# A change to a kernel

A Trainium2 kernel in raw Bass. Each change is traced through the code before it is run; then its result is given, and at the end why.

## The inputs

From the reference program:

~~~python
kernel_name = 'mk_recurrent_d2_jaxref_r8_56ee85'
~~~

The reference program's inputs, by name, type and shape:

~~~text
L0_attn_x: float32 [4, 1024, 128]
L0_attn_Wq: float32 [128, 128]
L0_attn_Wk: float32 [128, 128]
L0_attn_Wv: float32 [128, 128]
L0_attn_Wproj: float32 [128, 128]
L0_attn_lq1: float32 [8]
L0_attn_lk1: float32 [8]
L0_attn_lq2: float32 [8]
L0_attn_lk2: float32 [8]
L0_ffn_w_gate: float32 [352, 128]
L0_ffn_w_up: float32 [352, 128]
L0_ffn_w_down: float32 [128, 352]
L1_attn_Wq: float32 [128, 128]
L1_attn_Wk: float32 [128, 128]
L1_attn_Wv: float32 [128, 128]
L1_attn_Wo: float32 [128, 128]
L1_attn_norm_const: float32 [1, 16, 1, 1]
L1_ffn_wg: float32 [8, 128]
L1_ffn_w1: float32 [8, 256, 128]
L1_ffn_w3: float32 [8, 256, 128]
L1_ffn_w2: float32 [8, 128, 256]
~~~

## The kernel

This version passes the check below. Parts that the changes do not touch are left out, as marked.

~~~python
import math
from contextlib import ExitStack, contextmanager
import numpy as np
import concourse.bass as bass
from concourse import mybir
F32 = mybir.dt.float32
F16 = mybir.dt.float16
U32 = mybir.dt.uint32
ALU = mybir.AluOpType
ACT = mybir.ActivationFunctionType
AX = mybir.AxisListType
ds = bass.ds
P = 128
BATCH, T, C = 4, 1024, 128
TILES = BATCH * T // P
GT = 4
GROUPS = TILES // GT
GN = GT * P
HEADS0 = 8
SUB = 2 * HEADS0
HD = 8
QUADS = 4
# ... lines 23 to 25 left out
QC = 512
NQC = T // QC
INNER = 352
BLK = 16
ICH = [(0, 128), (128, 128), (256, 96)]
HEADS1 = 16
EXPERTS, EI = 8, 256
TB = T // P
FIRST = BATCH - 1
# ... lines 35 to 37 left out
ROW = C + 1
BODY = 6
TRIO = BODY // 2
BODIES = -(-((BATCH * 2 * T + EXPERTS * (P - 1)) // P) // BODY)
CROSS = BODIES // 2
LIST = CROSS * BODY
PARTS_OF = 3 * EXPERTS
SOON = 3
# ... lines 46 to 48 left out
LAMBDA_INIT = 0.8 - 0.6 * math.exp(-0.3 * 4)
# ... lines 50 to 56 left out
def bcast(ap, axis, n):
    wide = ap.unsqueeze(axis)
    shape = list(wide.shape)
    shape[axis] = n
    return wide.broadcast_to(shape)
def once(eng, sem, count):
# ... lines 63 to 70 stand in the diff
        def bank(name, banks=1, dt=F32):
            return ctx.enter_context(nc.psum_tensor(f"{label}_{name}", [P, banks * (512 if dt == F32 else 1024)], dt))[:, :]
        def sem(name):
            sems.append(nc.alloc_semaphore(name=f"{label}_{name}"))
            return sems[-1]
        yield sb, bank, sem
        nc.clear_and_free_semaphores(sems)
        nc.all_engine_barrier()
def load_x(eng, io, m, b, start=0, end=KB):
    src = io["L0_attn_x"].rearrange("b (t p) c -> b p t c", p=P)[b]
    dst = m.x[:, b * T:(b + 1) * T].rearrange("p (t c) -> p t c", c=C)
    return eng.dma_start(dst[:, start:end], src[:, start:end])
def project_phase(nc, io, m):
    with phase(nc, "project") as (sb, bank, sem), ExitStack() as ctx:
# ... lines 85 to 93 left out
        rot = [sb(f"rotated_{n}", GT * SUB * HD) for n in "qk"]
        parts = [[sb(f"parts_{n}{i}", GT * SUB * RB, F16) for n in "qk"] for i in range(2)]
        ps_xt = bank("ps_xt")
        ps_qkv = bank("ps_qkv", 4)
        ps_turn = [bank(f"ps_turn{i}", 1, F16) for i in range(2)]
        FP4 = 6 * P + INNER
        fp4_power, fp4_ratio = sb("fp4_power", FP4), sb("fp4_ratio", FP4)
# ... lines 101 to 107 stand in the diff
            "const_made", "ident_made", "eps_made", "v_summed", "v_centred"))
        v_sum = sb("value_weight_sum", HEADS0)
        jobs = []
        for gu in range(2):
# ... lines 112 to 118 stand in the diff
        squared = sem("squared")
# ... lines 120 to 126 stand in the diff
        qk_psum = qkv4[:, :, 0:2 * C].rearrange("p t (h d) -> p t h d", d=HD)
        part = [[x.rearrange("p (h s d) -> p h s d", s=4, d=HD) for x in pair] for pair in parts]
# ... lines 129 to 134 left out
        def run(eng, body, after=lambda u: None):
            def turn(u, odd, inner=False):
                body(*[(u + d, (odd + d) % 2) if inner or 0 <= u + d < GROUPS else None for d in (2, 1, 0, -1)])
            for u in range(-2, 1):
                turn(u, u % 2)
                after(u)
            with eng.Fori(0, GROUPS // 2 - 2) as it:
                turn(2 * it + 1, 1, True)
                turn(2 * it + 2, 0, True)
# ... lines 144 to 149 stand in the diff
            def body(a, b, c, d):
# ... lines 151 to 173 left out
                if c:
# ... lines 175 to 177 left out
                    cs = qcos.rearrange("p (t w h s d) -> p t w h s d", t=GT, w=2, s=2, d=HD // 2)
                    sn = qsin.rearrange("p (t w h s d) -> p t w h s d", t=GT, w=2, s=2, d=HD // 2)
# ... lines 180 to 187 stand in the diff
                    nc.vector.reciprocal(rstd, sdev).then_inc(rstd_made, 1)
# ... lines 189 to 217 left out
            def round_weights(start, end):
                for n in range(start, end):
# ... lines 220 to 233 stand in the diff
                    dve.wait_ge(ident_made, 1)
                    nc.vector.tensor_copy(m.ident16, m.ident).then_inc(ident_made, 1)
# ... lines 236 to 245 stand in the diff
            nc.vector.memset(m.eps_rms, RMS_EPS)
# ... lines 247 to 271 left out
        def _(pool):
# ... lines 273 to 287 left out
            nc.gpsimd.affine_select(out=heads, in_=heads, compare_op=ALU.is_ge, fill=0.0, base=0,
                                    pattern=[[-HD, HEADS1], [0, HD]], channel_multiplier=1).then_inc(const_made, 1)
            pool.wait_ge(const_made, 3)
            nc.gpsimd.affine_select(out=heads, in_=heads, compare_op=ALU.is_ge, fill=0.0, base=HD - 1,
                                    pattern=[[HD, HEADS1], [0, HD]], channel_multiplier=-1)
            run(pool, body)
# ... lines 294 to 304 stand in the diff
                    act.wait_ge(mom_made, g + 1)
                    nc.scalar.activation(sdev, moments.rearrange("p (t k) -> p t k", k=2)[:, :, 1], ACT.Sqrt,
                                         bias=m.eps_ln[:, 0:1]).then_inc(sdev_made, 1)
                if b:
                    g, odd = b
                    for h in range(2):
# ... lines 311 to 315 left out
                        nc.scalar.activation(dst[:, odd * GT + h * GT // 2:odd * GT + (h + 1) * GT // 2],
                                             qkv4[:, tiles, 2 * C:3 * C].rearrange("p t (w d) -> p t w d", d=C // PAIRS),
# ... lines 318 to 324 stand in the diff
                    act.wait_ge(summed, g + 1)
# ... lines 326 to 332 stand in the diff
                if a:
                    g, odd = a
                    act.wait_ge(x_turned, g + 1)
                    nc.scalar.activation(xn_t[odd], ps_xt, ACT.Copy).then_inc(xt_kept, 1)
                if d:
                    for q in range(2, QUADS):
                        keep(d, q)
# ... lines 340 to 347 stand in the diff
                for _ in range(n):
                    nc.tensor.matmul(ps_w[:, 0:P], m.ident, m.ident, start=True, stop=True)
# ... lines 350 to 361 left out
            def body(a, b, c, d):
# ... lines 363 to 381 left out
                if a:
# ... lines 383 to 386 left out
                    once(pe, xt_kept, g)
# ... lines 388 to 412 stand in the diff
        def seg(j, at=0):
            off = max(0, j * P - qc * QC)
            return j, off, at, QC - off
        first = qc * QC // P
# ... lines 417 to 419 left out
UNITS = chunk_units()
# ... lines 421 to 424 left out
    amax, scale, inverse, power = buf
# ... lines 426 to 428 left out
        return nc.vector.tensor_reduce(amax, blocks, AX.X, ALU.max, apply_absolute_value=True).then_inc(steps[0], 1)
# ... lines 430 to 447 left out
def attention_phase(nc, io, m):
    with phase(nc, "attend") as (sb, bank, sem), ExitStack() as ctx:
        ITER = BATCH * QUADS // 2
# ... lines 451 to 455 left out
        qk_slot = [sb(f"qk_slot{i}", 2 * T, F16) for i in range(2)]
        v_slot = [sb(f"v_slot{i}", KB * QUADS * RB) for i in range(2)]
        prob = [sb(f"prob{i}", 2 * QC) for i in range(PROBS)]
        NOB = QC // RB
# ... lines 460 to 466 left out
        ty = sb("down_tanh", P)
        AO, NH = 2 * KB * RB, 2 * KB * RB // (2 * HD)
        head_sq = sb("head_square", AO)
# ... lines 470 to 478 stand in the diff
        v_blank, v_staged = sem("v_blank"), [sem(f"v_staged{i}") for i in range(2)]
        s_made, exp_made = ([[sem(f"{n}{k}_{p}") for p in range(2)] for k in range(NU)] for n in ("s_made", "exp_made"))
# ... lines 481 to 489 left out
        hq_made, h_turned, h_kept, down_made, ty_made, g_made = (
            sem(n) for n in ("hq_made", "h_turned", "h_kept", "down_made", "ty_made", "g_made"))
# ... lines 492 to 507 left out
        def run(eng, place):
            def body(it, first=False):
                for n in range(TICKS):
                    place(it, n)
                    if not first and n + TICKS <= LATE:
                        place(it - 1, n + TICKS)
            body(0, True)
            with eng.Fori(1, ITER - 1) as it:
                body(it)
            body(ITER - 1)
            for n in range(TICKS, LATE + 1):
                place(ITER - 1, n)
        block = ctx.enter_context(nc.Block())
# ... lines 521 to 541 stand in the diff
            def stage_v(it, slot):
                src = m.v[:, ds(it * AO, AO)].rearrange("p (j h d) -> p j h d", h=QUADS, d=2 * HD)
# ... lines 544 to 564 left out
            def quad(it, slot, last=False, heads_of=None):
                for u, (qc, segs) in enumerate(UNITS):
                    k = slot * NU + u
# ... lines 568 to 574 stand in the diff
                    if segs[0][0] * P >= qc * QC:
# ... lines 576 to 593 left out
        def _(act):
# ... lines 595 to 605 left out
            def place(it, n):
                k, tick = divmod(n, 4)
                if (i := at_tile(n, GATE, 0)) is not None:
                    act.wait_ge(gate_made, 4 * it + i + 1)
                    nc.scalar.activation(th, buffer("gate", i)[:, 0:INNER], ACT.Tanh, scale=0.5).then_inc(th_made, 1)
                if k < STEPS and tick in (1, 3):
                    exp(it, k, tick // 2)
# ... lines 613 to 623 stand in the diff
            def divide_o(it, slot, qc):
                maps = o_t[qc].rearrange("p (c d) -> p c d", d=RB)
                dve.wait_ge(o_kept[qc], 2 * it + slot + 1)
                nc.vector.reciprocal(rden, maps[:, :, 2 * HD]).then_inc(den_made[qc], 1)
# ... lines 628 to 639 left out
            def place(it, n):
# ... lines 641 to 652 left out
                    nc.vector.scalar_tensor_tensor(out=h, in0=th, scalar=1.0, in1=buffer("gate", i)[:, 0:INNER], op0=ALU.add,
                                                   op1=ALU.mult).then_inc(u_made, 1)
# ... lines 655 to 657 left out
                    nc.vector.tensor_tensor(h, h, buffer("gate", i)[:, QC:QC + INNER], ALU.mult).then_inc(h_made, 1)
# ... lines 659 to 680 left out
                if n == LATE:
# ... lines 682 to 700 stand in the diff
# ... lines 701 to 722 left out
# ... lines 723 to 737 stand in the diff
                qc, segs = UNITS[u]
# ... lines 739 to 755 left out
            def gate(it, i):
                pe.wait_ge(xt_kept, it + 1)
                wait_free(it, "gate", i)
                nc.tensor.matmul(buffer("gate", i)[:, 0:INNER], xq_t[:, i * P:(i + 1) * P], m.gu_w[:, 0:INNER], start=True,
                                 stop=True).then_inc(gate_made, 1)
            def up(it, i):
                nc.tensor.matmul(buffer("gate", i)[:, QC:QC + INNER], xq_t[:, i * P:(i + 1) * P], m.gu_w[:, INNER:2 * INNER],
                                 start=True, stop=True).then_inc(up_made, 1)
# ... lines 764 to 802 left out
    src = m.slots.rearrange("(n p) c -> n p c", p=P)[ds(place, 1)].rearrange("a p c -> (a p) c")
    return sp.dma_start(m.x_pairs[s // TRIO][:, s % TRIO * ROW:(s % TRIO + 1) * ROW], src)
def scatter_rows(pool, m, rows, scattered):
    for t, c in rows:
        u, j = divmod(t, TB)
        pool.indirect_dma_start(m.slots, bass.IndirectOffsetOnAxis(m.slot_index[u][c][:, j:j + 1], 0),
                                m.rows[c][:, t * ROW:(t + 1) * ROW], None).then_inc(scattered, 16)
def linear_phase(nc, io, m):
    with phase(nc, "linear") as (sb, bank, sem), ExitStack() as ctx:
        HT = 2
        PARTS = TB // HT
        NH = TB * HEADS0
        hdev, hrstd = sb("head_dev", BATCH * NH), sb("head_rstd", BATCH * NH)
        y, y_t = sb("head_normed", T), sb("head_turned", T)
        NOB = T // RB
        prod = sb("gated", T)
# ... lines 819 to 822 left out
        qk = sb("qk1", TB * 2 * C)
# ... lines 824 to 831 left out
        before, earlier = sb("tokens_before", P), sb("parts_before", PARTS_OF * PARTS_OF)
# ... lines 833 to 841 left out
        after = sb("next_expert", BODIES, U32)
# ... lines 843 to 846 left out
        y_turned, proj_made, gated, x1_made = (sem(n) for n in ("y_turned", "proj_made", "gated", "x1_made"))
        stat_made, mom_made, sdev_made, rstd_made, shift_made = (sem(n) for n in (
# ... lines 849 to 855 stand in the diff
# ... lines 856 to 859 left out
        qkv_made, qk_squared, v_kept, nsum_made, nroot_made, nrec_made, qk_normed = (
            [sem(f"{n}{i}") for i in range(PARTS)] for n in (
                "qkv_made", "qk_squared", "v_kept", "nsum_made", "nroot_made", "nrec_made", "qk_normed"))
# ... lines 863 to 873 left out
        def run(eng, turn):
            for u in range(BATCH):
                turn(u, heads=u + 2 < BATCH, tokens=u + 1 < BATCH, result=u >= 1)
# ... lines 877 to 914 left out
            def gate(u):
                dve.wait_ge(proj_made, u + 1)
                nc.vector.scalar_tensor_tensor(out=prod, in0=ps_f, scalar=0.25, in1=batch(m.g0, u), op0=ALU.mult,
                                               op1=ALU.mult).then_inc(gated, 1)
                dve.wait_ge(gated, u + 1)
                nc.vector.tensor_tensor(batch(m.x, u), batch(m.x, u), prod, ALU.add).then_inc(x1_made, 1)
# ... lines 921 to 1107 left out
            spell_bodies()
# ... lines 1109 to 1115 stand in the diff
                pairs = [(u * TB + j, c) for j in range(TB) for c in range(2)]
# ... lines 1117 to 1141 left out
            pool.wait_ge(row_marked, 2)
            run(pool, turn)
# ... lines 1144 to 1152 stand in the diff
                act.wait_ge(mom_made, u + 1)
# ... lines 1154 to 1191 left out
            def turn(u, heads=True, tokens=True, result=True):
# ... lines 1193 to 1209 left out
                if tokens:
# ... lines 1211 to 1216 stand in the diff
            def project(u):
# ... lines 1218 to 1303 left out
                turn_q(u)
# ... lines 1305 to 1317 stand in the diff
        act_e, act_t = [sb(f"hidden{i}", EI) for i in range(3)], [sb(f"hidden_t{i}", EI) for i in range(2)]
        y_out = [sb(f"y_out{i}", TRIO * P) for i in range(2)]
# ... lines 1320 to 1330 stand in the diff
                "x_turned", "xt_kept", "h_made", "th_made", "silu_made", "a_made", "a_turned", "at_kept", "y_made", "y_kept"))
        goal_kept, goal_set, y_sent = ([sem(f"{n}{i}") for i in range(2)] for n in ("goal_kept", "goal_set", "y_sent"))
        y_loaded, weighed, summed, ty_made, gated, scaled, res_made, stored = (
            [sem(f"{n}{k}") for k in range(LINE)] for n in (
                "y_loaded", "weighed", "summed", "ty_made", "gated", "scaled", "res_made", "stored"))
        send_go = sem("send_go")
        y_v = m.outputs[SPARE:SPARE + 2 * BATCH * T].rearrange("(n p) c -> p n c", p=P)
        out_v = out.rearrange("b (t p) c -> p (b t) c", p=P)
        by_tile = lambda x: x.rearrange("p (t c) -> p t c", c=C)
        x_tile = lambda s: x_in[s // TRIO][:, s % TRIO * ROW:s % TRIO * ROW + C]
        choice = lambda k, w: y_in[k % LINE].rearrange("p (t w c) -> p t w c", w=2, c=C)[:, :, w]
        tile = lambda x, k, j: x[k % LINE][:, j * P:(j + 1) * P]
        tokens = lambda x, k: x[:, k * TT * P:(k + 1) * TT * P]
        def run(eng, pairs, rest):
            pairs(0, first=True)
            with eng.Fori(1, BODIES - AMID) as b:
                pairs(b)
            for n in range(AMID):
                b = BODIES - AMID + n
                pairs(b, last=b == BODIES - 1, part=n)
            rest(BODIES - 1)
        def hand_at(part, s, late):
            k, rest = divmod(BODY * part + s - late, 2) if part is not None else (-1, 0)
            return k if rest == 0 and 0 <= k < 2 * AMID else None
        ends = range(2 * AMID, HANDS)
        block = ctx.enter_context(nc.Block())
        @block.sync
        def _(sp):
            def load_next(b, wait_rows=False):
                for i in range(2):
# ... lines 1361 to 1367 stand in the diff
                once(sp, summed[k % LINE], k // LINE)
# ... lines 1369 to 1375 stand in the diff
                load_next(b)
# ... lines 1377 to 1382 left out
                load_y(k)
# ... lines 1384 to 1394 stand in the diff
            for k in range(LINE):
                sp.wait_ge(y_loaded[k], 16 * HANDS // LINE)
                sp.wait_ge(stored[k], 16 * HANDS // LINE)
        @block.gpsimd
        def _(pool):
            def send(b, i):
# ... lines 1401 to 1403 left out
                nc.gpsimd.tensor_copy(goal_now[i], goal[:, ds(BODY * b + TRIO * i, TRIO)]).then_inc(goal_set[i], 1)
                pool.wait_ge(goal_set[i], b + 1)
                for j in range(TRIO):
                    pool.wait_ge(y_kept[TRIO * i + j], b + 1)
# ... lines 1408 to 1439 stand in the diff
                c = s % 3
# ... lines 1441 to 1455 left out
            def weighted_sum(k):
                dve.wait_ge(y_loaded[k % LINE], 16 * (k // LINE + 1))
                dve.wait_ge(weighed[k % LINE], k // LINE + 1)
                for j in range(TT):
                    ins = nc.vector.scalar_tensor_tensor(out=tile(y_sum, k, j), in0=choice(k, 1)[:, j],
                                                         scalar=w_2[:, k * TT + j:k * TT + j + 1], in1=choice(k, 0)[:, j],
                                                         op0=ALU.mult, op1=ALU.add)
                ins.then_inc(summed[k % LINE], 1)
            def finish(k):
                dve.wait_ge(ty_made[k % LINE], k // LINE + 1)
# ... lines 1466 to 1474 stand in the diff
                        keep_goal(b, s // TRIO)
# ... lines 1476 to 1478 left out
                    elif not first:
# ... lines 1480 to 1502 stand in the diff
        def _(act):
            def keep_x(b, s):
                act.wait_ge(x_turned[s], b + 1)
                nc.scalar.activation(x_t[s % 3], ps_x[s % 2][:, 0:P], ACT.Copy).then_inc(xt_kept[s], 1)
            def keep_a(b, s):
# ... lines 1508 to 1514 stand in the diff
                    ins = nc.scalar.activation(choice(k, 0)[:, j], choice(k, 0)[:, j], ACT.Copy, scale=w_1[:, t:t + 1])
                ins.then_inc(weighed[k % LINE], 1)
            def gate(k):
                act.wait_ge(summed[k % LINE], k // LINE + 1)
                nc.scalar.activation(ty[k % LINE], y_sum[k % LINE], ACT.Tanh, scale=0.25).then_inc(ty_made[k % LINE], 1)
            def pairs(b, first=False, last=False, part=None):
                for s in range(SB):
# ... lines 1522 to 1533 left out
                    if (k := hand_at(part, s, 4)) is not None:
                        gate(k)
# ... lines 1536 to 1547 stand in the diff
# ... lines 1548 to 1618 left out
def build(nc, io, out):
    with ExitStack() as ctx:
        def sb(name, cols, dt=F32, ctx=ctx):
            return ctx.enter_context(nc.sbuf_tensor(name, [P, cols], dt))[:, :]
        m = Memory()
        m.slots = nc.dram_tensor("slots", (PLACES * P, ROW), F32, kind="Internal").ap()
# ... lines 1625 to 1628 left out
        m.ident, m.block_mask = sb("ident", P), sb("block_mask", P)
        m.eps_ln, m.eps_rms, m.eps_head = sb("eps_ln", 1), sb("eps_rms", 1), sb("eps_head", 1)
        with ExitStack() as layer0:
            m.gu_w, m.down_w = sb("gate_up_w", 2 * INNER, F32, layer0), sb("down_w", 3 * P, F32, layer0)
# ... lines 1633 to 1650 stand in the diff
# ... lines 1651 to 1667 left out
def kernel(**inputs):
# ... lines 1669 to 1679 left out
    for name, a in arrays.items():
        io[name] = nc.dram_tensor(name, a.shape, F32, kind="ExternalInput").ap()
# ... lines 1682 to 1684 left out
~~~

## The check

Each version is built for the chip and then run in the instruction-level simulator with its race detector on. The run must end, and the outputs must be finite and agree with the reference within bounds. A version can fail by a data race, a semaphore race, a deadlock, NaN or inf, wrong values, a read of memory that it has not written, or a refusal by the build. The simulator fills memory that was never written with NaN and refuses most reads of bytes that still belong to an earlier tile.

## Change 1, to the kernel above

~~~diff
--- before.py
+++ after.py
@@ -63,8 +63,8 @@
     if not (isinstance(count, int) and count <= 0):
         eng.wait_ge(sem, count)
 @contextmanager
-def phase(nc, label):
-    sems = []
+def phase(nc, label, carried=()):
+    sems = list(carried)
     with ExitStack() as ctx:
         def sb(name, cols, dt=F32):
             return ctx.enter_context(nc.sbuf_tensor(f"{label}_{name}", [P, cols], dt))[:, :]
@@ -101,7 +101,7 @@
         fp4_amax, fp4_scale, fp4_inverse = (sb(f"fp4_{n}", FP4 // BLK) for n in ("amax", "scale", "inverse"))
         ps_w = bank("ps_w")
         fp4_step = [sem(f"fp4_step{i}") for i in range(8)]
-        w_turned, w_kept = sem("w_turned"), sem("w_kept")
+        w_turned, w_kept = sem("w_turned"), [sem(f"w_kept{j}") for j in range(3)]
         x_in, fp4_in = [sem(f"x_in{b}") for b in range(1, BATCH)], sem("fp4_in")
         x_first, att_in, rope_in, small_in = [sem(f"x_first{i}") for i in range(2)], sem("att_in"), sem("rope_in"), sem("small_in")
         const_made, ident_made, eps_made, v_summed, v_centred = (sem(n) for n in (
@@ -112,7 +112,10 @@
             jobs.append([(fp4_ratio[0:r, (3 * gu + i) * P:(3 * gu + i + 1) * P], r, P) for i, (_, r) in enumerate(ICH)])
         jobs.append([(fp4_ratio[:, 6 * P + s:6 * P + s + r], P, r) for s, r in ICH])
         w_dst = [m.gu_w[:, 0:INNER], m.gu_w[:, INNER:2 * INNER]]
-        W_TURNS = [GROUPS - 3, GROUPS - 2, GROUPS - 1]
+        ps_of = [ps_w, ps_xt, ps_w]
+        lam_prod, lam_sum = sb("lam_prod", 2 * HD), sb("lam_sum", 2)
+        norm_exp, norm_sig = sb("norm_exp", HEADS1), sb("norm_sig", HEADS1)
+        norm_raised, norm_step, lam_step = sem("norm_raised"), sem("norm_step"), sem("lam_step")
         normed, x_turned, xt_kept = sem("normed"), sem("x_turned"), sem("xt_kept")
         xn_saved = [sem(f"xn_saved{i}") for i in range(2)]
         stat_made, mom_made, sdev_made, rstd_made = (sem(n) for n in ("stat_made", "mom_made", "sdev_made", "rstd_made"))
@@ -120,7 +123,8 @@
         qkv_made, v_kept, half_normed = ([sem(f"{n}{h}") for h in range(2)] for n in ("qkv_made", "v_kept", "half_normed"))
         summed, rooted, rrms_made = (sem(n) for n in ("summed", "rooted", "rrms_made"))
         turned = sem("turned")
-        rotated, q_high, k_high, q_low, k_low = (sem(n) for n in ("rotated", "q_high", "k_high", "q_low", "k_low"))
+        rotated = [sem(f"rotated_{n}") for n in "qk"]
+        q_high, k_high, q_low, k_low = (sem(n) for n in ("q_high", "k_high", "q_low", "k_low"))
         qk_turned = [sem(f"qk_turned{i}") for i in range(QUADS)]
         qk_kept = [sem(f"qk_kept{i}") for i in range(QUADS)]
         qkv4 = ps_qkv.rearrange("p (t c) -> p t c", c=512)
@@ -144,6 +148,11 @@
             for u in range(GROUPS - 3, GROUPS + 1):
                 turn(u, u % 2)
                 after(u)
+        def qk_home(group, q):
+            g, odd = group
+            dst = m.qk[:, ds((g - odd) * (QUADS * T) + q * 2 * T, 2 * T)].rearrange("p (w n) -> p w n", w=2)
+            return dst[:, :, odd * GN:(odd + 1) * GN], ps_turn[q % 2].rearrange("p (w n) -> p w n", w=2)
+        LAST_GROUP = (GROUPS - 1, (GROUPS - 1) % 2)
         block = ctx.enter_context(nc.Block())
         @block.vector
         def _(dve):
@@ -180,8 +189,8 @@
                     for w in range(2):
                         r = rot[w].rearrange("p (t h s d) -> p t h s d", t=GT, s=2, d=HD // 2)
                         nc.vector.tensor_tensor(r[:, :, :, 0], cs[:, :, w, :, 0], sn[:, :, w, :, 1], ALU.add)
-                        ins = nc.vector.tensor_tensor(r[:, :, :, 1], cs[:, :, w, :, 1], sn[:, :, w, :, 0], ALU.subtract)
-                    ins.then_inc(rotated, 1)
+                        nc.vector.tensor_tensor(r[:, :, :, 1], cs[:, :, w, :, 1], sn[:, :, w, :, 0],
+                                                ALU.subtract).then_inc(rotated[w], 1)
                 if a:
                     g, odd = a
                     dve.wait_ge(sdev_made, g + 1)
@@ -220,14 +229,19 @@
                     ins = fp4_part(nc, dve, n, m.fp4_nat, fp4_buf, fp4_ratio, 1e-12, fp4_step, 1)
                     if n == FP4_PARTS - 1:
                         ins.then_inc(fp4_step[7], 1)
-            def keep_weights(j):
-                dve.wait_ge(w_turned, j + 1)
-                if j < len(w_dst):
-                    ins = nc.vector.tensor_copy(w_dst[j], ps_w[:, 0:INNER])
-                else:
-                    for i, (_, r) in enumerate(ICH):
-                        ins = nc.vector.tensor_copy(m.down_w[0:r, i * P:(i + 1) * P], ps_w[0:r, i * P:(i + 1) * P])
-                ins.then_inc(w_kept, 1)
+            def keep_last(q):
+                dve.wait_ge(qk_turned[q], GROUPS)
+                dst, turned_qk = qk_home(LAST_GROUP, q)
+                nc.vector.tensor_copy(dst, turned_qk).then_inc(qk_kept[q], 1)
+            def small_factors():
+                dve.wait_ge(norm_raised, 1)
+                nc.vector.tensor_scalar(norm_exp, norm_exp, 1.0, None, ALU.add).then_inc(norm_step, 1)
+                dve.wait_ge(small_in, 16 * 5)
+                nc.vector.tensor_tensor(lam_prod, m.lam_in[:, 0:2 * HD], m.lam_in[:, 2 * HD:4 * HD], ALU.mult).then_inc(lam_step, 1)
+                dve.wait_ge(norm_step, 1)
+                nc.vector.reciprocal(norm_sig, norm_exp).then_inc(norm_step, 1)
+                dve.wait_ge(lam_step, 1)
+                nc.vector.tensor_reduce(lam_sum, lam_prod.rearrange("p (a d) -> p a d", d=HD), AX.X, ALU.add).then_inc(lam_step, 1)
             def after(u):
                 if u == -2:
                     centre_values()
@@ -236,10 +250,18 @@
                 if u == -1:
                     dve.wait_ge(fp4_in, 16 * 7)
                     round_weights(0, 3)
-                if u == 0:
+                if u == GROUPS - 1:
                     round_weights(3, FP4_PARTS)
-                if u - 1 in W_TURNS:
-                    keep_weights(W_TURNS.index(u - 1))
+                    small_factors()
+                if u == GROUPS:
+                    keep_last(1)
+                    dve.wait_ge(w_turned, 2)
+                    nc.vector.tensor_copy(w_dst[1], ps_of[1][:, 0:INNER]).then_inc(w_kept[1], 1)
+                    keep_last(3)
+                    dve.wait_ge(w_turned, 3)
+                    for i, (_, r) in enumerate(ICH):
+                        ins = nc.vector.tensor_copy(m.down_w[0:r, i * P:(i + 1) * P], ps_of[2][0:r, i * P:(i + 1) * P])
+                    ins.then_inc(w_kept[2], 1)
             for c in (2, 5):
                 nc.vector.memset(m.fp4_nat[96:128, c * P:(c + 1) * P], 0.0)
             nc.vector.memset(m.eps_head, LN_EPS / (1.0 - LAMBDA_INIT) ** 2)
@@ -294,11 +316,9 @@
         @block.scalar
         def _(act):
             def keep(group, q):
-                g, odd = group
-                act.wait_ge(qk_turned[q], g + 1)
-                dst = m.qk[:, ds((g - odd) * (QUADS * T) + q * 2 * T, 2 * T)].rearrange("p (w n) -> p w n", w=2)
-                nc.scalar.activation(dst[:, :, odd * GN:(odd + 1) * GN], ps_turn[q % 2].rearrange("p (w n) -> p w n", w=2),
-                                     ACT.Copy).then_inc(qk_kept[q], 1)
+                act.wait_ge(qk_turned[q], group[0] + 1)
+                dst, turned_qk = qk_home(group, q)
+                nc.scalar.activation(dst, turned_qk, ACT.Copy).then_inc(qk_kept[q], 1)
             def body(a, b, c, d):
                 if a:
                     g, odd = a
@@ -318,7 +338,7 @@
                                              ACT.Copy).then_inc(v_kept[h], 1)
                 if c:
                     g, odd = c
-                    act.wait_ge(rotated, g + 1)
+                    act.wait_ge(rotated[0], g + 1)
                     nc.scalar.activation(part[odd][0][:, :, 0:2], bcast(rot_h[0], 2, 2), ACT.Copy).then_inc(q_high, 1)
                 if b:
                     g, odd = b
@@ -326,7 +346,18 @@
                     nc.scalar.activation(sroot, ssum, ACT.Sqrt, bias=m.eps_rms[:, 0:1], scale=1.0 / HD).then_inc(rooted, 1)
                 if c:
                     g, odd = c
+                    act.wait_ge(rotated[1], g + 1)
                     nc.scalar.activation(part[odd][1][:, :, 0::2], bcast(rot_h[1], 2, 2), ACT.Copy).then_inc(k_high, 1)
+                if d and not c:
+                    keep(d, 0)
+                    act.wait_ge(w_turned, 1)
+                    nc.scalar.activation(w_dst[0], ps_of[0][:, 0:INNER], ACT.Copy).then_inc(w_kept[0], 1)
+                    keep(d, 2)
+                    act.wait_ge(norm_step, 2)
+                    nc.scalar.activation(m.norm_div, norm_sig, ACT.Exp, scale=-math.log(T))
+                    act.wait_ge(lam_step, 2)
+                    nc.scalar.activation(m.lam_exp, lam_sum, ACT.Exp)
+                    return
                 if d:
                     for q in range(2):
                         keep(d, q)
@@ -340,8 +371,12 @@
             act.dma_start(m.att_w, io["att_w_laid"]).then_inc(att_in, 16)
             act.dma_start(m.rope.rearrange("p (t k) -> p t k", k=HD),
                           io["rope"].rearrange("(t p) k -> p t k", p=P)).then_inc(rope_in, 16)
+            def after(u):
+                if u == GROUPS - 2:
+                    act.wait_ge(small_in, 16 * 5)
+                    nc.scalar.activation(norm_exp, m.norm_in, ACT.Exp, scale=-1.0).then_inc(norm_raised, 1)
             act.wait_ge(eps_made, 1)
-            run(act, body)
+            run(act, body, after)
         @block.tensor
         def _(pe):
             def stay_awake(n):
@@ -388,25 +423,29 @@
                     for j in range(GT):
                         ins = nc.tensor.transpose(ps_xt[:, j * P:(j + 1) * P], xn[odd][:, j * P:(j + 1) * P], m.ident)
                     ins.then_inc(x_turned, 1)
+                if d and not c:
+                    pe.wait_ge(fp4_step[7], 1)
+                    turn_weights(0)
+                    turn_weights(1)
                 if d:
                     if a:
                         stay_awake(6)
                     turn_quads(d, range(2, QUADS))
+                    if c and not a:
+                        stay_awake(8)
                 elif b:
                     stay_awake(12)
-            def after(u):
-                if u not in W_TURNS:
-                    return
-                j = W_TURNS.index(u)
-                pe.wait_ge(fp4_step[7], 1)
-                once(pe, w_kept, j)
+                if d and not c:
+                    pe.wait_ge(w_kept[0], 1)
+                    turn_weights(2)
+            def turn_weights(j):
                 at = 0
                 for src, rows, cols in jobs[j]:
-                    ins = nc.tensor.transpose(ps_w[0:cols, at:at + rows], src, m.ident[0:rows, 0:rows])
+                    ins = nc.tensor.transpose(ps_of[j][0:cols, at:at + rows], src, m.ident[0:rows, 0:rows])
                     at += rows
                 ins.then_inc(w_turned, 1)
             pe.wait_ge(ident_made, 1)
-            run(pe, body, after)
+            run(pe, body)
 def chunk_units():
     units = []
     for qc in range(NQC):
@@ -470,9 +509,7 @@
         zeros = sb("zeros", ROW)
         ring = [bank(f"ring{i}", 2) for i in range(3)]
         ps_o, ps_f = bank("ps_o"), bank("ps_f")
-        lam_prod, lam_sum, lam_exp = sb("lam_prod", 2 * HD), sb("lam_sum", 2), sb("lam_exp", 2)
-        norm_exp, norm_sig, norm_div = sb("norm_exp", HEADS1), sb("norm_sig", HEADS1), sb("norm_div", HEADS1)
-        lam_step, norm_step, act_small = sem("lam_step"), sem("norm_step"), sem("act_small")
+        lam_made = sem("lam_made")
         zero_made, slots_blank = sem("zero_made"), sem("slots_blank")
         qk_staged = [sem(f"qk_staged{i}") for i in range(2)]
         mask_go = sem("mask_go")
@@ -521,21 +558,21 @@
         @block.sync
         def _(sp):
             for slot in range(2):
-                sp.dma_start(qk_slot[slot], m.qk[:, slot * 2 * T:(slot + 1) * 2 * T]).then_inc(qk_staged[slot], 16)
+                sp.dma_start(qk_slot[slot], m.qk[:, (slot + 2) * 2 * T:(slot + 3) * 2 * T]).then_inc(qk_staged[slot], 16)
             blanks = PLACES // BLANK
             blank = m.slots.rearrange("(a p r) c -> a p r c", p=P, r=BLANK)
             def clear(a):
                 sp.dma_start(blank[ds(a, 1)].rearrange("a p r c -> (a p) r c"), bcast(zeros, 1, BLANK)).then_inc(slots_blank, 16)
             sp.wait_ge(zero_made, 1)
-            with sp.Fori(0, ITER - 1) as it:
+            with sp.Fori(1, ITER - 1) as it:
                 for slot in range(2):
                     sp.wait_ge(s_made[NU - 1][1], 2 * it + slot + 1)
                     sp.dma_start(qk_slot[slot], m.qk[:, ds((2 * it + slot + 2) * 2 * T, 2 * T)]).then_inc(qk_staged[slot], 16)
-                    clear(2 * it + slot)
-            for a in range(2 * (ITER - 1), blanks):
+                    clear(2 * it - 2 + slot)
+            for a in range(2 * (ITER - 2), blanks):
                 clear(a)
             for slot in range(2):
-                sp.wait_ge(qk_staged[slot], 16 * ITER)
+                sp.wait_ge(qk_staged[slot], 16 * (ITER - 1))
             sp.wait_ge(slots_blank, 16 * blanks)
         @block.gpsimd
         def _(pool):
@@ -568,7 +605,7 @@
                     if u == 3 and not last:
                         once(pool, pv_made[NU - 1], 2 * it + slot)
                         if slot == 0:
-                            pool.wait_ge(lam_step, 3)
+                            pool.wait_ge(lam_made, 1)
                         stage_v(it + slot, 1 - slot)
                     if u == 6 and heads_of is not None:
                         square_heads(heads_of)
@@ -613,11 +650,6 @@
                 if (i := at_tile(n, DOWN + 1, 0)) is not None:
                     act.wait_ge(down_made, 4 * it + i + 1)
                     nc.scalar.activation(ty, ps_f[:, 0:P], ACT.Tanh, scale=0.25).then_inc(ty_made, 1)
-            nc.scalar.activation(norm_exp, m.norm_in, ACT.Exp, scale=-1.0).then_inc(act_small, 1)
-            act.wait_ge(lam_step, 2)
-            nc.scalar.activation(lam_exp, lam_sum, ACT.Exp).then_inc(act_small, 1)
-            act.wait_ge(norm_step, 2)
-            nc.scalar.activation(norm_div, norm_sig, ACT.Exp, scale=-math.log(T)).then_inc(act_small, 1)
             run(act, place)
         @block.vector
         def _(dve):
@@ -682,19 +714,11 @@
                     dve.wait_ge(head_squared, it + 1)
                     nc.vector.tensor_reduce(m.head_var[:, ds(it * NH, NH)], head_sq.rearrange("p (n d) -> p n d", d=2 * HD),
                                             AX.X, ALU.add).then_inc(head_var_made, 1)
-            nc.vector.tensor_tensor(lam_prod, m.lam_in[:, 0:2 * HD], m.lam_in[:, 2 * HD:4 * HD], ALU.mult).then_inc(lam_step, 1)
-            dve.wait_ge(lam_step, 1)
-            nc.vector.tensor_reduce(lam_sum, lam_prod.rearrange("p (a d) -> p a d", d=HD), AX.X, ALU.add).then_inc(lam_step, 1)
-            dve.wait_ge(act_small, 1)
-            nc.vector.tensor_scalar(norm_exp, norm_exp, 1.0, None, ALU.add).then_inc(norm_step, 1)
-            dve.wait_ge(norm_step, 1)
-            nc.vector.reciprocal(norm_sig, norm_exp).then_inc(norm_step, 1)
             for part in range(FP4_PARTS):
                 round_x(0, part)
-            dve.wait_ge(act_small, 3)
-            nc.vector.tensor_scalar(m.lam, lam_exp[:, 1:2], lam_exp[:, 0:1], -LAMBDA_INIT, ALU.subtract, ALU.add).then_inc(lam_step, 1)
+            nc.vector.tensor_scalar(m.lam, m.lam_exp[:, 1:2], m.lam_exp[:, 0:1], -LAMBDA_INIT, ALU.subtract, ALU.add).then_inc(lam_made, 1)
             mask = m.block_mask.rearrange("p (h d) -> p h d", d=HD)
-            nc.vector.tensor_tensor(mask, mask, bcast(norm_div, 2, HD), ALU.mult)
+            nc.vector.tensor_tensor(mask, mask, bcast(m.norm_div, 2, HD), ALU.mult)
             run(dve, place)
         @block.tensor
         def _(pe):
@@ -723,15 +747,17 @@
             def scores(it, k, pair):
                 slot, u = divmod(k, NU)
                 qc, segs = UNITS[u]
+                first = isinstance(it, int) and it == 0
+                qk = m.qk[:, slot * 2 * T:(slot + 1) * 2 * T] if first else qk_slot[slot]
                 if u == 0:
-                    pe.wait_ge(qk_staged[slot], 16 * it + 16)
+                    once(pe, qk_staged[slot], 16 * it)
                 wait_free(it, "scores", k, pair)
                 dst = buffer("scores", k, pair)
                 for j, off, at, cols in segs:
                     for s in range(2):
                         rows = slice(RB * (2 * pair + s), RB * (2 * pair + s + 1))
-                        ins = nc.tensor.matmul(dst[:, s * QC + at:s * QC + at + cols], qk_slot[slot][rows, T + j * P:T + (j + 1) * P],
-                                               qk_slot[slot][rows, qc * QC + off:(qc + 1) * QC], start=True, stop=True)
+                        ins = nc.tensor.matmul(dst[:, s * QC + at:s * QC + at + cols], qk[rows, T + j * P:T + (j + 1) * P],
+                                               qk[rows, qc * QC + off:(qc + 1) * QC], start=True, stop=True)
                 ins.then_inc(s_made[u][pair], 1)
             def values(it, k):
                 slot, u = divmod(k, NU)
@@ -849,7 +875,7 @@
             "stat_made", "mom_made", "sdev_made", "rstd_made", "shift_made"))
         normed, x_turned, xt_kept = ([sem(f"{n}{h}") for h in range(2)] for n in ("normed", "x_turned", "xt_kept"))
         row_copied = sem("row_copied")
-        row_marked, x_loaded, soon_scattered = sem("row_marked"), sem("x_loaded"), sem("soon_scattered")
+        row_marked, x_loaded = sem("row_marked"), sem("x_loaded")
         const_made, logits_made, hot_made, rank_made = (sem(n) for n in (
             "const_made", "logits_made", "hot_made", "rank_made"))
         route = [sem(f"route{i}") for i in range(ROUTE_STEPS)]
@@ -1109,7 +1135,10 @@
         @block.gpsimd
         def _(pool):
             def scatter(u, part):
-                pool.wait_ge(nsum_made[part], u + 2)
+                if u < FIRST - 1:
+                    pool.wait_ge(nsum_made[part], u + 2)
+                elif part >= 1:
+                    pool.wait_ge(nsum_made[part - 1], u + 2)
                 pool.wait_ge(row_copied, 16 * (u + 1))
                 pool.wait_ge(index_made, u + 1)
                 pool.sem_inc(scatter_go, 1)
@@ -1144,9 +1173,8 @@
             pool.wait_ge(row_copied, 16 * BATCH)
             pool.wait_ge(index_made, BATCH)
             pool.sem_inc(scatter_go, 1)
-            scatter_rows(pool, m, [(t, c) for t in range(FIRST * TB, FIRST * TB + SOON) for c in range(2)], soon_scattered)
+            scatter_rows(pool, m, [(t, c) for t in range(FIRST * TB, FIRST * TB + SOON) for c in range(2)], m.rows_scattered)
             pool.wait_ge(scattered, 16 * 2 * FIRST * TB)
-            pool.wait_ge(soon_scattered, 16 * 2 * SOON)
         @block.scalar
         def _(act):
             def dev(u):
@@ -1211,6 +1239,8 @@
                     root_qk(u + 1, 0)
                 keep_q(u)
             run(act, turn)
+            act.wait_ge(route[8], BATCH)
+            nc.scalar.activation(m.gap_exp, m.gap, ACT.Exp)
             keep_s(BATCH - 1)
         @block.tensor
         def _(pe):
@@ -1305,13 +1335,13 @@
             run(pe, turn)
             attend(BATCH - 1)
 def expert_phase(nc, io, out, m):
-    with phase(nc, "expert") as (sb, bank, sem), ExitStack() as ctx:
+    with phase(nc, "expert", [m.rows_scattered]) as (sb, bank, sem), ExitStack() as ctx:
         SB = BODY
         TT = 4
         HANDS, LINE = TILES // TT, 4
         AMID = 2
         EARLY = CROSS - 1
-        gap_exp, w_1, w_2 = sb("gap_exp", TILES), sb("weight1", TILES), sb("weight2", TILES)
+        w_1, w_2 = sb("weight1", TILES), sb("weight2", TILES)
         x_in = m.x_pairs
         x_t = [sb(f"x_t{i}", P) for i in range(3)]
         th, silu = [sb(f"tanh{i}", EI) for i in range(3)], [sb(f"silu{i}", EI) for i in range(3)]
@@ -1320,11 +1350,12 @@
         goal, spare = sb("goal", BODIES * BODY, U32), sb("spare_row", BODY, U32)
         goal_now = [sb(f"goal_now{i}", TRIO, U32) for i in range(2)]
         y_in = [sb(f"y_in{k}", 2 * TT * P) for k in range(LINE)]
-        y_sum, ty, res = ([sb(f"{n}{k}", TT * P) for k in range(LINE)] for n in ("y_sum", "y_tanh", "result"))
+        y_sum, ty = ([sb(f"{n}{k}", TT * P) for k in range(LINE)] for n in ("y_sum", "y_tanh"))
+        res = [sb(f"result{k}", TT * P) for k in range(HANDS)]
         ps_h = [bank(f"ps_h{i}") for i in range(3)]
         ps_x, ps_a = ([bank(f"{n}{i}") for i in range(2)] for n in ("ps_x", "ps_a"))
         ps_y = bank("ps_y")
-        weigh_go, rows_scattered, spare_made = sem("weigh_go"), sem("rows_scattered"), sem("spare_made")
+        weigh_go, spare_made = sem("weigh_go"), sem("spare_made")
         x_loaded = [sem(f"x_loaded{i}") for i in range(2)]
         x_turned, xt_kept, h_made, th_made, silu_made, a_made, a_turned, at_kept, y_made, y_kept = (
             [sem(f"{n}{i}") for i in range(SB)] for n in (
@@ -1361,7 +1392,7 @@
                     sp.wait_ge(x_turned[TRIO * i + TRIO - 1], b + 1)
                     sp.wait_ge(goal_kept[i], b + 1)
                     if wait_rows and i == 0:
-                        sp.wait_ge(rows_scattered, 16 * 2 * (TB - SOON))
+                        sp.wait_ge(m.rows_scattered, 16 * 2 * TB)
                     for s in range(TRIO * i, TRIO * i + TRIO):
                         load_tile(sp, m, s, BODY * (b + 1) + s).then_inc(x_loaded[i], 16)
             def load_y(k):
@@ -1369,7 +1400,7 @@
                 sp.dma_start(by_tile(y_in[k % LINE]), y_v[:, 2 * k * TT:2 * (k + 1) * TT]).then_inc(y_loaded[k % LINE], 16)
             def store(k):
                 sp.wait_ge(res_made[k % LINE], k // LINE + 1)
-                sp.dma_start(out_v[:, k * TT:(k + 1) * TT], by_tile(res[k % LINE])).then_inc(stored[k % LINE], 16)
+                sp.dma_start(out_v[:, k * TT:(k + 1) * TT], by_tile(res[k])).then_inc(stored[k % LINE], 16)
             OLD = SEEN // BODY
             load_next(0)
             with sp.Fori(1, CROSS - 1) as b:
@@ -1384,11 +1415,10 @@
             for b in range(OLD + 1, BODIES - 1):
                 load_next(b)
             load_y(4), load_y(5)
-            store(0), store(1)
             for i in range(2):
                 sp.wait_ge(y_sent[i], 16 * TRIO * BODIES)
             load_y(6), load_y(7)
-            for k in range(2, HANDS):
+            for k in range(HANDS):
                 store(k)
             for i in range(2):
                 sp.wait_ge(x_loaded[i], 16 * TRIO * (BODIES - 1))
@@ -1408,32 +1438,23 @@
                     pool.sem_inc(send_go, 1)
                     pool.indirect_dma_start(m.outputs, bass.IndirectOffsetOnAxis(goal_now[i][:, j:j + 1], 0),
                                             y_out[i][:, j * P:(j + 1) * P], None).then_inc(y_sent[i], 16)
-            def weigh(k):
-                pool.wait_ge(weigh_go, 4)
-                pool.wait_ge(y_loaded[k % LINE], 16 * (k // LINE + 1))
-                nc.gpsimd.tensor_tensor(choice(k, 0), choice(k, 0), bcast(w_1[:, k * TT:(k + 1) * TT], 2, C),
-                                        ALU.mult).then_inc(weighed[k % LINE], 1)
             def add_x(k):
                 pool.wait_ge(scaled[k % LINE], k // LINE + 1)
-                nc.gpsimd.tensor_tensor(res[k % LINE], res[k % LINE], tokens(m.x, k), ALU.add).then_inc(res_made[k % LINE], 1)
+                nc.gpsimd.tensor_tensor(res[k], res[k], tokens(m.x, k), ALU.add).then_inc(res_made[k % LINE], 1)
             nc.gpsimd.iota(spare, pattern=[[P, BODY]], base=0, channel_multiplier=1).then_inc(spare_made, 1)
             later = [(t, c) for t in range(FIRST * TB + SOON, TILES) for c in range(2)]
             for b in range(EARLY):
                 for i in range(2):
                     n = 2 * b + i
-                    scatter_rows(pool, m, later[n * len(later) // (2 * EARLY):(n + 1) * len(later) // (2 * EARLY)], rows_scattered)
+                    scatter_rows(pool, m, later[n * len(later) // (2 * EARLY):(n + 1) * len(later) // (2 * EARLY)], m.rows_scattered)
                     send(b, i)
             with pool.Fori(EARLY, BODIES - 1) as b:
                 for i in range(2):
                     send(b, i)
             send(BODIES - 1, 0)
-            add_x(0), add_x(1)
             send(BODIES - 1, 1)
-            add_x(2), add_x(3)
-            weigh(5)
-            add_x(4), add_x(5)
-            weigh(7)
-            add_x(6), add_x(7)
+            for k in range(2 * AMID):
+                add_x(k)
         @block.vector
         def _(dve):
             def activate(b, s):
@@ -1466,9 +1487,11 @@
                 nc.vector.scalar_tensor_tensor(out=y_sum[k % LINE], in0=ty[k % LINE], scalar=1.0, in1=y_sum[k % LINE], op0=ALU.add,
                                                op1=ALU.mult).then_inc(gated[k % LINE], 1)
                 dve.wait_ge(gated[k % LINE], k // LINE + 1)
-                once(dve, stored[k % LINE], 16 * (k // LINE))
-                nc.vector.scalar_tensor_tensor(out=res[k % LINE], in0=y_sum[k % LINE], scalar=0.25, in1=tokens(m.s1, k),
+                nc.vector.scalar_tensor_tensor(out=res[k], in0=y_sum[k % LINE], scalar=0.25, in1=tokens(m.s1, k),
                                                op0=ALU.mult, op1=ALU.mult).then_inc(scaled[k % LINE], 1)
+                if k in ends:
+                    dve.wait_ge(scaled[k % LINE], k // LINE + 1)
+                    nc.vector.tensor_tensor(res[k], res[k], tokens(m.x, k), ALU.add).then_inc(res_made[k % LINE], 1)
             def pairs(b, first=False, last=False, part=None):
                 for s in range(SB):
                     if s % TRIO == 0:
@@ -1480,23 +1503,21 @@
                         keep_y(b - 1, SB + s - 2)
                     if (k := hand_at(part, s, 3)) is not None:
                         weighted_sum(k)
-                    if (k := hand_at(part, s, 5)) is not None:
+                    if (k := hand_at(part, s, 5)) is not None and k < 2 * AMID - 1:
                         finish(k)
             def rest(b):
                 for s in (SB - 2, SB - 1):
                     keep_y(b, s)
-                for k in ends:
-                    weighted_sum(k)
-                    if k % 2 == 1:
-                        finish(k - 1)
-                        finish(k)
+                finish(2 * AMID - 1)
+                for k in ends[::2]:
+                    weighted_sum(k), weighted_sum(k + 1)
+                    finish(k), finish(k + 1)
+            nc.vector.tensor_scalar(w_1, m.gap_exp, 1.0, None, ALU.add).then_inc(weigh_go, 1)
             dve.wait_ge(weigh_go, 1)
-            nc.vector.tensor_scalar(w_1, gap_exp, 1.0, None, ALU.add).then_inc(weigh_go, 1)
+            nc.vector.reciprocal(w_1, w_1).then_inc(weigh_go, 1)
             dve.wait_ge(weigh_go, 2)
-            nc.vector.reciprocal(w_1, w_1).then_inc(weigh_go, 1)
+            nc.vector.tensor_tensor(w_2, m.gap_exp, w_1, ALU.mult).then_inc(weigh_go, 1)
             dve.wait_ge(weigh_go, 3)
-            nc.vector.tensor_tensor(w_2, gap_exp, w_1, ALU.mult).then_inc(weigh_go, 1)
-            dve.wait_ge(weigh_go, 4)
             dve.wait_ge(spare_made, 1)
             run(dve, pairs, rest)
         @block.scalar
@@ -1508,7 +1529,7 @@
                 act.wait_ge(a_turned[s], b + 1)
                 nc.scalar.activation(act_t[s % 2], ps_a[s % 2][:, 0:EI], ACT.Copy).then_inc(at_kept[s], 1)
             def weigh(k):
-                act.wait_ge(weigh_go, 4)
+                act.wait_ge(weigh_go, 3)
                 act.wait_ge(y_loaded[k % LINE], 16 * (k // LINE + 1))
                 for j in range(TT):
                     t = k * TT + j
@@ -1536,12 +1557,10 @@
             def rest(b):
                 keep_a(b, SB - 1)
                 for k in ends[::2]:
-                    weigh(k)
-                    gate(k)
-                    gate(k + 1)
+                    weigh(k), weigh(k + 1)
+                    gate(k), gate(k + 1)
             for s in range(2):
                 keep_x(0, s)
-            nc.scalar.activation(gap_exp, m.gap, ACT.Exp).then_inc(weigh_go, 1)
             run(act, pairs, rest)
         @block.tensor
         def _(pe):
@@ -1633,18 +1652,20 @@
             m.rope, m.ident16 = sb("rope_table", KB * HD, F32, layer0), sb("ident16", P, F16, layer0)
             m.lam, m.lam_in, m.norm_in = sb("lam", 1, F32, layer0), sb("lam_in", 4 * HD, F32, layer0), sb("norm_in", HEADS1, F32, layer0)
             m.qk = sb("qk_parts", BATCH * QUADS * 2 * T, F16, layer0)
+            m.lam_exp, m.norm_div = sb("lam_exp", 2, F32, layer0), sb("norm_div", HEADS1, F32, layer0)
             with ExitStack() as natural:
                 m.fp4_nat = sb("fp4_nat", 6 * P + INNER, F32, natural)
                 project_phase(nc, io, m)
             m.ao, m.g0 = m.v, m.xn
             attention_phase(nc, io, m)
         m.w13, m.w2, m.wg = sb("w13", EXPERTS * 2 * EI), sb("w2", EXPERTS * EI), sb("wg", EXPERTS)
-        m.s1, m.gap = sb("attn1_out", BATCH * T), sb("logit_gap", TILES)
+        m.s1, m.gap, m.gap_exp = sb("attn1_out", BATCH * T), sb("logit_gap", TILES), sb("gap_exp", TILES)
         m.rows = [sb(f"rows{c}", TILES * ROW) for c in range(2)]
         m.slot_index = [[sb(f"slot_index{u}_{c}", TB, U32) for c in range(2)] for u in range(BATCH)]
         m.tile_place = sb("tile_place", BODIES * BODY, U32)
         m.x_pairs = [sb(f"x_pairs{i}", TRIO * ROW) for i in range(2)]
         m.body_experts = sb("body_experts", BODIES, U32)
+        m.rows_scattered = nc.alloc_semaphore(name="rows_scattered")
         linear_phase(nc, io, m)
         expert_phase(nc, io, out, m)
 _INS = ["L0_attn_x", "L0_attn_Wq", "L0_attn_Wk", "L0_attn_Wv", "L0_attn_Wproj", "L0_attn_lq1", "L0_attn_lk1",
~~~

### Trace

**Step 1. The diff in order.**
- `phase` takes `carried` semaphores, which it clears at its end.
- Project: `w_kept` becomes three semaphores. `ps_of = [ps_w, ps_xt, ps_w]` replaces `W_TURNS`. New `lam_prod`, `lam_sum`, `norm_exp`, `norm_sig` and their semaphores. `rotated` is split in two.
- Project engines: DVE gets `keep_last`, `small_factors` and a new `after`. ACT gets a last-group branch and `after`. PE turns weights inside `body`.
- Attention: small factors leave, `lam_made` arrives. Iteration 0 reads `m.qk` directly, `qk_slot` starts with pairs 2 and 3, and `clear` indices shift.
- Linear: scatter pacing changes for `u = 2`. `soon_scattered` is merged into `m.rows_scattered`. ACT computes `m.gap_exp`.
- Expert: `res` goes from 4 to 8 buffers, stores move to the end, pool `weigh` goes away, and `add_x` runs after both last sends. DVE adds x for `ends`, `finish(3)` moves to `rest`, and `weigh_go` counts drop by one.
- Build: `m.lam_exp`, `m.norm_div`, `m.gap_exp` and `m.rows_scattered` are created.

**Step 2. Project, last group.** TILES = 32 and GROUPS = 8. `run` covers u = -2..0, 1..4, 5..8. `d and not c` holds only at u = 8, with d = 7. PE turns weights 0 into `ps_w` and 1 into `ps_xt`, turns quads 2 and 3, waits `w_kept[0] >= 1`, then turns weights 2 into `ps_w`. ACT runs `keep(d, 0)`, waits `w_turned >= 1`, copies and increments `w_kept[0]`. DVE runs `keep_last(1)`, then waits `w_turned >= 2`. Is there a cycle? Quad 2 needs the ACT keep of quad 0, and quad 3 needs `keep_last(1)`. Both come before any wait on weights 2, so the chain drains. The last read of `ps_xt` as x is `xt_kept` 8; the qkv matmul's wait is in omitted lines.

**Step 3. Small factors.** ACT `after(6)` waits `small_in >= 80` and raises `norm_exp`. DVE at u = 7 waits `norm_raised`, adds 1 (`norm_step` 1), multiplies lambda (`lam_step` 1), waits `norm_step >= 1`, reciprocates (2), waits `lam_step >= 1`, reduces (2). ACT at u = 8 waits for 2 on both. Each read after write has its wait. The DMAs that raise `small_in` are omitted.

**Step 4. `rotated` split.** The increment sits on the second write of each half. DVE is strict FIFO, so the first write precedes it. ACT waits `rotated[0]` before the q read and `rotated[1]` before the k read. That closes the printed reads.

**Step 5. Attention slots.** ITER = 8. The first DMA fills each slot with pair slot+2, for it = 1. PE waits `16 * it`: none at 0, 16 at 1, 112 at 7. SP at it = 1 waits `s_made >= 3 + slot` and loads pair 4+slot; at it = 6 it loads 14+slot. Seven DMAs per slot match `16 * (ITER - 1)`. Each refill follows PE's use of the previous one, so a count cannot be filled by a later DMA. `clear` covers 0..11 in the loop and then starts at 12. The placement of `scores` calls is omitted. `lam_made` reaches 1 after `m.lam`; the inputs `m.lam_exp` and `m.norm_div` come from the earlier phase across its barrier.

**Step 6. Scatter carried across phases.** SOON gives 6 DMAs and `later` gives 2*(8-3) = 10, so 16*16 = 256 = `16 * 2 * TB`. Could an early tile read a SOON row still in flight? BODIES = 12, CROSS = 6, LIST = 36. The three older batches give 6144 rows, or 48 tiles, of which at least 40 are full over eight experts. Early tiles need none of the last batch if the list uses those; the list code is omitted, but the ten `later` DMAs already rely on it. The semaphore is not in linear's clear list, and expert clears it after the wait for 256. The loosened `nsum_made` wait leaves `row_copied` and `index_made` guarding the data.

**Step 7. `m.gap_exp`.** ACT waits `route[8] >= BATCH` before the Exp; which step writes `m.gap` is omitted. In expert, DVE's three steps reach `weigh_go` 3 with a wait between each, and ACT waits for 3.

**Step 8. Expert buffers.** HANDS = 8, LINE = 4, `ends` = 4..7. `finish` runs 0, 1, 2 in `pairs` (`k < 3`) and 3 at the start of `rest`. `weighted_sum(7)` overwrites `y_sum[3]` after `finish(3)`, with DVE's wait `gated[0] >= 2` in `finish(4)` between the two. `gate(7)` waits `summed[3] >= 2`, so `ty[3]` is free. With `weigh(5)` on ACT, `weighed[1]` reaches 2 only after `y_loaded[1] >= 32`, which follows `summed[1] >= 1`. `res` grows by 4 * 2 KiB = 8 KiB per partition; the full total cannot be formed.

**Step 9. Who raises `res_made`?** Pool: `add_x(k)` for k = 0..3 ends `.then_inc(res_made[k % LINE], 1)`. DVE: `if k in ends` adds x and ends `.then_inc(res_made[k % LINE], 1)`. So `res_made[0]` gets one increment from Pool (k = 0) and one from DVE (k = 4). SP's `store(0)` waits `res_made[0] >= 1` and reads `res[0]`.

Is Pool's increment ordered before DVE's? `add_x(0)` comes after `send(BODIES - 1, 1)`, which waits for `y_kept` and issues three indirect DMAs. DVE in `rest` runs `keep_y` 4 and 5, `finish(3)`, `weighted_sum(4)` and `(5)`, then `finish(4)`. Its waits for hand 4 are `y_loaded[0] >= 32`, `weighed[0] >= 2`, `ty_made[0] >= 2`, `gated[0] >= 2` and `scaled[0] >= 2`. `load_y(4)` follows `summed[0] >= 1`, the others come from ACT or DVE, and none comes from `add_x(0)`.

The removed line `once(dve, stored[k % LINE], 16 * (k // LINE))` was the link. It held `finish(4)` until `store(0)` had landed, and so until the increment of `add_x(0)`. With `res[k]` distinct, the buffer needs no such wait, but the counter did.

**Step 10. Consequence.** If DVE's `finish(4)` increments first, `store(0)` passes at 1 and can read `res[0]` while Pool is adding x, or before. The same holds for indices 1, 2 and 3. For 2 and 3, `load_y(6)` and `(7)` wait `y_sent`, which follows the sends but not `add_x(2)` and `(3)`. For `store(4)`, the value 2 needs both increments and is sound.

**Step 11. Weighing.** Project and attention close in the printed lines, and the riskiest omitted ones are `route[8]` and `small_in`. The expert tail has two unordered increments, from Pool and DVE, that can each meet the same wait for 1. This exists on every schedule as a missing order, whereas wrong output bytes need unlucky timing. The forecast is a semaphore race on `res_made`, with the data race on `res[0]` as its shadow.

Verdict before the run: it fails with a semaphore race (chance of passing: 8 in 100).

### Result

The version failed with a semaphore race.

~~~text
SemaphoreRace: DVE (I-6207) increments semaphore 195:expert_res_made0 from 1 to 2 and is not ordered after SP (I-5587)'s wait for it >= 1, which can be met by Pool (I-5947) (incremented it to 1) and also by this update: on hardware the wait may pass after either.
~~~

## Trying a fix

Step 9 found this fault. In the message, the Pool increment of expert_res_made0 to 1 is `add_x(0)`, the DVE increment from 1 to 2 is `finish(4)`, and the SP wait for 1 is in `store(0)`. The repair tried here gives one counter per hand, as `res[k]` already has one buffer per hand.

~~~diff
--- before.py
+++ after.py
@@ -1366,4 +1366,5 @@
                 "y_loaded", "weighed", "summed", "ty_made", "gated", "scaled", "res_made", "stored"))
         send_go = sem("send_go")
+        res_made += [sem(f"res_made{k}") for k in range(LINE, HANDS)]
         y_v = m.outputs[SPARE:SPARE + 2 * BATCH * T].rearrange("(n p) c -> p n c", p=P)
         out_v = out.rearrange("b (t p) c -> p (b t) c", p=P)
@@ -1400,5 +1401,5 @@
                 sp.dma_start(by_tile(y_in[k % LINE]), y_v[:, 2 * k * TT:2 * (k + 1) * TT]).then_inc(y_loaded[k % LINE], 16)
             def store(k):
-                sp.wait_ge(res_made[k % LINE], k // LINE + 1)
+                sp.wait_ge(res_made[k], 1)
                 sp.dma_start(out_v[:, k * TT:(k + 1) * TT], by_tile(res[k])).then_inc(stored[k % LINE], 16)
             OLD = SEEN // BODY
@@ -1441,5 +1442,5 @@
             def add_x(k):
                 pool.wait_ge(scaled[k % LINE], k // LINE + 1)
-                nc.gpsimd.tensor_tensor(res[k], res[k], tokens(m.x, k), ALU.add).then_inc(res_made[k % LINE], 1)
+                nc.gpsimd.tensor_tensor(res[k], res[k], tokens(m.x, k), ALU.add).then_inc(res_made[k], 1)
             nc.gpsimd.iota(spare, pattern=[[P, BODY]], base=0, channel_multiplier=1).then_inc(spare_made, 1)
             later = [(t, c) for t in range(FIRST * TB + SOON, TILES) for c in range(2)]
@@ -1492,5 +1493,5 @@
                 if k in ends:
                     dve.wait_ge(scaled[k % LINE], k // LINE + 1)
-                    nc.vector.tensor_tensor(res[k], res[k], tokens(m.x, k), ALU.add).then_inc(res_made[k % LINE], 1)
+                    nc.vector.tensor_tensor(res[k], res[k], tokens(m.x, k), ALU.add).then_inc(res_made[k], 1)
             def pairs(b, first=False, last=False, part=None):
                 for s in range(SB):
~~~

Each `res_made[k]` now has one increment and one wait for 1: Pool feeds 0 to 3 and DVE feeds 4 to 7, so no foreign increment can meet a wait. Four more semaphores are needed; number 195 in the message suggests that the 256 suffice. `scaled` is raised by DVE alone, in order, and `stored` is awaited only at its full 32. A second fault in the unreached tail remains possible but unlikely. Chance of passing: 88 in 100.

The patched version passed the check.

The run confirms that eight `res_made` semaphores satisfy the check and that four more fit; the patched version was not run on a chip. The patch cures the fault: no increment by another engine can meet a store's wait. It adds no wait and keeps all of the change, at the price of four semaphores. `scaled` is still shared by index, but DVE alone raises it, so the printed code shows no other place to mend.

## Why change 1 failed

By the rule that the message applies, an increment that a wait did not count but that could also meet it must be ordered after that wait, or after the increments which it counted. Before the change both orders held: DVE's `once(dve, stored[k % LINE], 16 * (k // LINE))` followed SP's store, and Pool alone raised `res_made`, in its own order.

A chip could be harmed too. Engines run independently, so if DVE comes first, `store(0)` may send `res[0]` before x is added. How often that happens was not measured; SP reaches the stores only after its `y_sent` waits, so the window may be small.

The trace in hindsight. The forecast was right, by the real cause. Step 9 decided it: it named both incrementers of `res_made[0]` and the removed `stored` wait that had ordered them. Recounted, these hold: `store(0)` waits for 1, the removed wait held `finish(4)` at `stored[0]` 16, `res` grows by 8 KiB per partition, and the scatter wait is 256.

The patched version differs from the failing one only in `res_made`, so its pass shows that the check accepts the rest, including the omitted parts on which steps 2, 3, 5, 6 and 7 leaned (qkv wait, `small_in`, placement of `scores`, list code, writer of `m.gap`). The data race on `res[0]`, named as a shadow in step 11, was never reported by itself, and the patched version shows none.

To carry over. When a wait on a reused buffer is dropped because the buffer now has one copy per turn, check whether that wait also ordered the increments of a semaphore still shared modulo the old count, above all if a second engine now increments it.
